# A change to a kernel

A Trainium2 kernel in Tile for eight cores. Each change is traced through the code before it is run; then its result is given, and at the end why.

## The inputs

From the reference program:

~~~python
kernel_name = 'mk_vit_tower_cls_d1_tok_img2048_r4_cd61d4'
~~~

The reference program's inputs, by name, type and shape, before any split over the cores:

~~~text
x: bfloat16 [16, 256, 64, 2]
cls_tok: bfloat16 [1, 1, 512]
L0_tok_log_dt: bfloat16 [256]
L0_tok_B_ri: bfloat16 [256, 64, 2]
L0_tok_inv_A_real: bfloat16 [256, 64]
L0_tok_A_imag: bfloat16 [256, 64]
L0_attn_gamma: bfloat16 [512]
L0_attn_beta: bfloat16 [512]
L0_attn_W_in: bfloat16 [512, 384]
L0_attn_b_in: bfloat16 [384]
L0_attn_W_out: bfloat16 [128, 512]
L0_attn_b_out: bfloat16 [512]
L0_attn_W_skip: bfloat16 [512, 512]
L0_attn_b_skip: bfloat16 [512]
L0_ffn_gate_w: bfloat16 [512, 8]
L0_ffn_w_gate: bfloat16 [8, 512, 352]
L0_ffn_w_up: bfloat16 [8, 512, 352]
L0_ffn_w_down: bfloat16 [8, 352, 512]
L0_ffn_sw_gate: bfloat16 [512, 704]
L0_ffn_sw_up: bfloat16 [512, 704]
L0_ffn_sw_down: bfloat16 [704, 512]
~~~

## The kernel

This version passes the check below. Parts that the changes do not touch are left out, as marked.

~~~python
from concourse import mybir, bass
from concourse.libnrt import PhysicalAddress, get_dma_mask_from_physical, logical_to_physical_core_id
from concourse.masks import make_identity
F32 = mybir.dt.float32
BF16 = mybir.dt.bfloat16
U32 = mybir.dt.uint32
I32 = mybir.dt.int32
ALU = mybir.AluOpType
ACTF = mybir.ActivationFunctionType
AX = mybir.AxisListType
_R = ("core_a", "core_b", "hbm")
def input_shard_spec():
# ... lines 13 to 19 left out
def kernel(tc, ins, outs):
    nc = tc.nc
    V, S, G, T = nc.vector, nc.scalar, nc.gpsimd, nc.tensor
# ... lines 23 to 26 left out
    with es:
        cp = es.enter_context(tc.sbuf_pool(name="const", bufs=1))
        wk = es.enter_context(tc.sbuf_pool(name="work", bufs=2))
        pgu = es.enter_context(tc.psum_pool(name="pgu", bufs=4))
        py_ = es.enter_context(tc.psum_pool(name="py", bufs=2))
        pm = es.enter_context(tc.psum_pool(name="pm", bufs=2))
        ts = contextlib.ExitStack()
        ats = contextlib.ExitStack()
        ap = ats.enter_context(tc.sbuf_pool(name='att', bufs=1, side="right"))
        tp = ts.enter_context(tc.sbuf_pool(name='tok', bufs=1))
        def ps(shape, dt=F32):
            return pm.tile(shape, dt, name="pm", tag="pm")
        def acc(shape, dt=F32):
            return pgu.tile(shape, dt, name="pgu", tag="pgu")
        def psy(shape, dt=F32):
            return py_.tile(shape, dt, name="py", tag="py")
        par = tp.tile([16, 4, 2, 64], BF16, name="par")
        br = tp.tile([16, 2, 64, 2], BF16, name="br")
        ldt = tp.tile([16, 2], BF16, name="ldt")
# ... lines 46 to 50 left out
        xt = tp.tile([128, 4, 128], BF16, name="xt")
        nc.sync.dma_start(out=xt[:], in_=ins["x"].rearrange("c h n r -> (c h) (n r)").rearrange("(i p) f -> p i f", p=128))
        vec = cp.tile([23, 128], BF16, name="vec")
        vrows = [("L0_attn_gamma", 0, 4), ("L0_attn_beta", 4, 8), ("L0_attn_b_in", 8, 11), ("L0_attn_b_out", 15, 19), ("L0_attn_b_skip", 19, 23)]
        for name, r0, r1 in vrows:
            nc.sync.dma_start(out=vec[r0:r1, :], in_=ins[name].rearrange("(k p) -> k p", p=128))
        nc.sync.dma_start(out=vec[11:15, :], in_=ins["cls_tok"].rearrange("a b (k p) -> (a b k) p", p=128))
        b12 = cp.tile([2, 512], BF16, name="b12")
        nc.sync.dma_start(out=b12[0:1], in_=ins["L0_attn_b_out"][:].unsqueeze(0))
        nc.sync.dma_start(out=b12[1:2], in_=ins["L0_attn_b_skip"][:].unsqueeze(0))
        ident = cp.tile([128, 128], BF16, name="ident")
        make_identity(nc, ident[:])
        mhalf = cp.tile([128, 8], F32, name="mhalf")
        G.memset(mhalf[:], -0.5)
        junk = cp.tile([128, 1], F32, name="junk")
        S.activation(junk[:], mhalf[:, 0:1], ACTF.Exp)
        win = ap.tile([128, 4, 384], BF16, name="win")
        nc.sync.dma_start(out=win[:], in_=ins["L0_attn_W_in"].rearrange("(k p) s -> p k s", p=128))
# ... lines 69 to 81 left out
        swd = cp.tile([128, 6, 512], BF16, name="swd")
        def load_expert(e):
            nc.sync.dma_start(out=wg[:, e], in_=ins["L0_ffn_w_gate"][e].rearrange("(k p) s -> p k s", p=128))
            nc.sync.dma_start(out=wu[:, e], in_=ins["L0_ffn_w_up"][e].rearrange("(k p) s -> p k s", p=128))
            nc.sync.dma_start(out=wd[:, e, 0:2], in_=ins["L0_ffn_w_down"][e, 0:256].rearrange("(k p) s -> p k s", p=128))
            nc.sync.dma_start(out=wd[32:128, e, 2], in_=ins["L0_ffn_w_down"][e, 256:352])
        for e in range(6):
            load_expert(e)
        def load_rest(z):
            for e in range(6, 8):
                for w in (wg, wu):
                    G.tensor_copy(w[0:1, e, 0, 0:1], z)
                G.tensor_copy(wd[0:1, e, 0, 0:1], z)
                G.tensor_copy(wd[32:33, e, 2, 0:1], z)
                load_expert(e)
            G.tensor_copy(swd[0:1, 0, 0:1], z)
            G.tensor_copy(swd[64:65, 5, 0:1], z)
            nc.sync.dma_start(out=swd[:, 0:5], in_=ins["L0_ffn_sw_down"][0:640, :].rearrange("(k p) s -> p k s", p=128))
            nc.sync.dma_start(out=swd[64:128, 5], in_=ins["L0_ffn_sw_down"][640:704, :])
        pP = ps([128, 5, 16], BF16)
        for k in range(2):
            T.transpose(pP[:, k], par[:, k].rearrange("g a n -> g (a n)"), ident[0:16, 0:16])
        V.tensor_copy(par[:, 2], br[:, :, :, 0])
        V.tensor_copy(par[:, 3], br[:, :, :, 1])
        ldtb = tp.tile([16, 2, 64], BF16, name="ldtb")
        S.copy(ldtb[:], ldt[:].unsqueeze(2).to_broadcast([16, 2, 64]))
        T.transpose(pP[:, 4], ldtb[:].rearrange("g a n -> g (a n)"), ident[0:16, 0:16])
        for k in range(2, 4):
            T.transpose(pP[:, k], par[:, k].rearrange("g a n -> g (a n)"), ident[0:16, 0:16])
        sm = tp.tile([128, 24, 16], F32, name="sm")
        AR, DT, AI, BR, BI, ZR, ZI, U1, ZI2, U2, DEN, Q, GR, GI, A1, A2, B1, B2, ZQ = range(19)
        f = lambda k: sm[:, k]
        S.activation(f(DT), pP[:, 4], ACTF.Exp)
        S.activation(f(AR), pP[:, 0], ACTF.Exp)
        V.tensor_copy(f(AI), pP[:, 1])
        S.copy(sm[:, BR:BI + 1], pP[:, 2:4])
        S.activation(junk[:], f(AR)[:, 0:1], ACTF.Silu)
        V.scalar_tensor_tensor(f(ZR), f(AR), -0.5, f(DT), ALU.mult, ALU.mult)
        V.scalar_tensor_tensor(f(ZI), f(AI), 0.5, f(DT), ALU.mult, ALU.mult)
        V.tensor_scalar(f(U1), f(ZR), -1.0, 1.0, ALU.mult, ALU.add)
        V.tensor_mul(f(ZI2), f(ZI), f(ZI))
        V.tensor_mul(f(U2), f(U1), f(U1))
        V.tensor_add(f(DEN), f(U2), f(ZI2))
        V.reciprocal(f(DEN), f(DEN))
        V.tensor_mul(f(ZQ), f(ZR), f(ZR))
        V.tensor_add(f(ZQ), f(ZQ), f(ZI2))
        V.tensor_scalar(f(ZQ), f(ZQ), -1.0, 1.0, ALU.mult, ALU.add)
        va = tp.tile([128, 2, 17, 16], F32, name="va")
        G.memset(va[:, 0, 0], 1.0)
        G.memset(va[:, 1, 0], 0.0)
# ... lines 132 to 189 stand in the diff
        hT = ap.tile([128, 4, 16, 32], BF16, name="hT")
        def gen_w(gh):
            gs = slice(8 * gh, 8 * gh + 8)
            cb = ct[:, :, :, gs].rearrange("p a c g -> p (a c) g").unsqueeze(1).to_broadcast([128, 4, 32, 8])
            V.tensor_tensor(w1[gh][:].rearrange("p l a c g -> p l (a c) g"), cb, v0b[:, 0, :, gs].unsqueeze(2).to_broadcast([128, 4, 32, 8]), ALU.mult)
            for a in range(2):
                V.tensor_tensor(w2[gh][:, :, 1 - a], ct[:, a, :, gs].unsqueeze(1).to_broadcast([128, 4, 16, 8]),
                                v0b[:, 2 - a, :, gs].unsqueeze(2).to_broadcast([128, 4, 16, 8]), ALU.mult)
            if gh == 1:
                V.tensor_tensor(w1[gh][:], w1[gh][:], w2[gh][:], ALU.add)
        def gen_v(gh):
            gs = slice(8 * gh, 8 * gh + 8)
            for t, src in enumerate((vab, va2)):
                for pl in range(2):
                    V.tensor_tensor(v1[gh][:, t, pl], src[:, pl, :, gs].unsqueeze(1).to_broadcast([128, 8, 16, 8]),
                                    vbb[:, t, :, gs].unsqueeze(2).to_broadcast([128, 8, 16, 8]), ALU.mult)
        def k_mm(gh):
            ws = (w1, w2) if gh == 0 else (w1,)
            pk = [acc([128, 8, 4, 16]) for _ in range(2)]
            ms = [(t, pl, w) for t in range(2) for pl in range(2) for w in ws]
            for g in range(8):
                for m, (t, pl, w) in enumerate(ms):
                    for a in range(2):
                        pa_ = slice(64 * a, 64 * a + 64)
                        T.matmul(pk[a][:, g], lhsT=v1[gh][pa_, t, pl, :, :, g],
                                 rhs=w[gh][pa_, :, pl, :, g],
                                 start=(m == 0), stop=(m == len(ms) - 1))
            for a in range(2):
# ... lines 218 to 300 stand in the diff
            for j in range(nt):
                V.max(mx[:, j], lg[:, j])
                V.max_index(ix[:, j], mx[:, j], lg[:, j])
            ixf = pool.tile([128, nt, 2], F32, name="ixf" + tag, tag="ixf" + tag)
            V.tensor_copy(ixf[:], ix[:, :, 0:2])
            m12 = pool.tile([128, nt, 2, 8], BF16, name="m12" + tag, tag="m12" + tag)
            V.tensor_tensor(m12[:], iota8[:].unsqueeze(1).unsqueeze(1).to_broadcast([128, nt, 2, 8]), ixf[:].unsqueeze(3).to_broadcast([128, nt, 2, 8]), ALU.is_equal)
            return m12, mx
        def weights(eng, lg, mx, m12, nt, pool, tag, out_):
            dl = pool.tile([128, nt, 9], F32, name="dl" + tag, tag="dl" + tag)
            tt = pool.tile([128, nt, 9], F32, name="tt" + tag, tag="tt" + tag)
            ex = pool.tile([128, nt, 9], F32, name="ex" + tag, tag="ex" + tag)
            sm_ = pool.tile([128, nt], F32, name="sm" + tag, tag="sm" + tag)
            cm = pool.tile([128, nt, 8], F32, name="cm" + tag, tag="cm" + tag)
            eng.tensor_tensor(dl[:, :, 0:8], lg, mx[:, :, 0:1].to_broadcast([128, nt, 8]), ALU.subtract)
            eng.tensor_tensor(dl[:, :, 8], mx[:, :, 1], mx[:, :, 0], ALU.subtract)
            S.activation(tt[:], dl[:], ACTF.Tanh, scale=0.5)
            eng.tensor_scalar(ex[:], tt[:], -1.0, 1.0, ALU.mult, ALU.add)
            V.reciprocal(ex[:], ex[:])
            eng.tensor_scalar(tt[:], tt[:], 1.0, None, ALU.add)
            eng.tensor_tensor(ex[:], tt[:], ex[:], ALU.mult)
            V.tensor_reduce(sm_[:], ex[:, :, 0:8], AX.X, ALU.add)
            V.reciprocal(sm_[:], sm_[:])
            eng.tensor_tensor(cm[:], ex[:, :, 8:9].to_broadcast([128, nt, 8]), m12[:, :, 1], ALU.mult)
            eng.tensor_tensor(cm[:], cm[:], m12[:, :, 0], ALU.add)
# ... lines 326 to 333 stand in the diff
        gx = small([128, 4, 8])
        lgc = small([128, 8])
        hd, hd2, hj, ht, hv = small([128, 4]), small([128, 4]), small([128, 4]), small([128, 2]), small([128, 2])
        def cls_h_mm():
            pyc = acc([128, 4])
            for o in range(4):
                for k in range(4):
                    T.matmul(pyc[:, o:o + 1], lhsT=wskip[:, k, 128 * o:128 * o + 128], rhs=x1c[:, k:k + 1], start=(k == 0), stop=False)
                T.matmul(pyc[:, o:o + 1], lhsT=wout[:, 128 * o:128 * o + 128], rhs=yc[:], start=False, stop=True)
            S.copy(h1c[:], pyc[:])
        def cls_h_add():
            for r0 in (11, 15, 19):
                G.tensor_tensor(h1c[:], h1c[:], vcol[:, r0:r0 + 4], ALU.add)
        def cls_sum(x, q):
            S.activation(hj[:], x, ACTF.Copy, accum_out=ht[:, q:q + 1])
        def cls_sum_mm(q):
            p = acc([128, 1])
            T.matmul(p[:], lhsT=mean[:], rhs=ht[:, q:q + 1], start=True, stop=True)
            S.copy(hv[:, q:q + 1], p[:])
        def cls_center():
            G.tensor_scalar(hd[:], h1c[:], hv[:, 0:1], None, ALU.subtract)
            G.tensor_tensor(hd2[:], hd[:], hd[:], ALU.mult)
        def cls_norm():
            v = hv[:, 1:2]
            G.tensor_scalar(v, v, EPS, None, ALU.add)
            G.tensor_tensor(v, v, mhalf[:, 0:1], ALU.pow)
            G.tensor_scalar(xnc[:], hd[:], v, None, ALU.mult)
            G.tensor_tensor(gx[:], gw[:], xnc[:].unsqueeze(2).to_broadcast([128, 4, 8]), ALU.mult)
            G.tensor_copy(xnT[:, :, 256], xnc[:])
        def cls_logits():
            plc = acc([128, 8])
            for k in range(4):
                T.matmul(plc[:], lhsT=onef[:], rhs=gx[:, k], start=(k == 0), stop=(k == 3))
            S.copy(lgc[:], plc[:])
        def cls_route():
            lg1 = lgc[:].unsqueeze(1)
            m12c, mxc = top2(lg1, 1, ap, "c")
            weights(V, lg1, mxc, m12c, 1, ap, "c", cwt[:])
        stri = cp.tile([128, 128], BF16, name="stri")
        G.affine_select(out=stri[:], in_=ones[:], pattern=[[1, 128]], compare_op=ALU.is_gt, fill=0.0, base=0, channel_multiplier=-1)
        iota = cp.tile([128, 128, 8], BF16, name="iota")
        G.iota(iota[:], [[1, 128], [0, 8]], base=0, channel_multiplier=0, allow_small_or_imprecise_dtypes=True)
        eoff = cp.tile([128, 8], F32, name="eoff")
        G.iota(eoff[:], [[128, 8]], base=-1, channel_multiplier=0, allow_small_or_imprecise_dtypes=True)
        tokid = cp.tile([128, 2], F32, name="tokid")
# ... lines 379 to 387 stand in the diff
        pidc = ap.tile([128, 1], F32, name="pidc")
        V.tensor_copy(pidc[:], iota8[:, bass.ds(pid_v, 1)])
        V.memset(wd[0:32, :, 2], 0.0)
        V.memset(swd[0:64, 5], 0.0)
        ts.close()
        mp = es.enter_context(tc.sbuf_pool(name='moe', bufs=1))
        x2T = ap.tile([128, 4, 512], BF16, name="x2T")
        xnT = cp.tile([128, 4, 520], BF16, name="xnT")
        xn = mp.tile([128, 4, 512], BF16, name="xn")
        t1s = cp.tile([128, 4, 512], F32, name="t1s")
        skb = ap.tile([128, 4, 512], BF16, name="skb")
        rs2i = cp.tile([128, 4], F32, name="rs2i")
        cols = lambda i: slice(128 * i, 128 * i + 128)
        ncol = lambda i: slice(128 * i + 8 * (i // 2), 128 * i + 8 * (i // 2) + 128)
        dg = ap.tile([128, 512], F32, name="dg")
        ab = ap.tile([128, 512], F32, name="ab")
        th = ap.tile([128, 512], F32, name="th")
        al = ap.tile([128, 512], F32, name="al")
        ub = ap.tile([128, 512], F32, name="ub")
        hl = ap.tile([128, 2, 256], F32, name="hl")
        pr = ap.tile([128, 2, 256], F32, name="pr")
        yT = ap.tile([128, 512], BF16, name="yT")
        hb1 = ap.tile([128, 1], F32, name="hb1")
        G.tensor_scalar(hb1[:], binc[:, 1:2], 0.5, None, ALU.mult)
        st = [ap.tile([128, 2, 6], F32, name=f"st{a}") for a in range(2)]
        mv = [ap.tile([128, 2, 2], F32, name=f"mv{a}") for a in range(2)]
        q0 = [ap.tile([128, 2], F32, name=f"q0{a}") for a in range(2)]
        q1 = [ap.tile([128, 2], F32, name=f"q1{a}") for a in range(2)]
        r0 = [ap.tile([128, 2], F32, name=f"r0{a}") for a in range(2)]
        r1 = [ap.tile([128, 2], F32, name=f"r1{a}") for a in range(2)]
        nb = [ap.tile([128, 2], F32, name=f"nb{a}") for a in range(2)]
        x2 = [ap.tile([128, 512], BF16, name=f"x2{i}") for i in range(4)]
        ph = [None, None]
        px = [None, None]
        def pre_t(a):
            ph[a] = psy([128, 2, 512], BF16)
            for j in range(2):
                for l in range(4):
                    T.transpose(ph[a][:, j, 128 * l:128 * l + 128], hT[:, l, 8 * a + 4 * j:8 * a + 4 * j + 4].rearrange("p c h -> p (c h)"), ident[:])
        def pre_s(a, js=(0, 1)):
            for j in js:
                V.bn_stats(st[a][:, j], ph[a][:, j])
            if 1 not in js:
                return
            for j in range(2):
                V.bn_aggr(mv[a][:, j], st[a][:, j])
            V.tensor_scalar(q0[a][:], mv[a][:, :, 1], 1.0 + EPS, EPS * EPS, ALU.mult, ALU.add)
            G.tensor_tensor(r0[a][:], q0[a][:], mhalf[:, 0:2], ALU.pow)
        def pre_x(a):
            V.scalar_tensor_tensor(nb[a][:], mv[a][:, :, 0], -1.0, r0[a][:], ALU.mult, ALU.mult)
            S.activation(x2[2 * a][:], ph[a][:, 0], ACTF.Identity, bias=nb[a][:, 0:1], scale=r0[a][:, 0:1])
            V.tensor_scalar(x2[2 * a + 1][:], ph[a][:, 1], mv[a][:, 1, 0:1], r0[a][:, 1:2], ALU.subtract, ALU.mult)
        def pre_xt(a):
            px[a] = [ps([128, 2, 256], BF16) for _ in range(2)]
            for j in (1, 0):
                for l in range(4):
                    T.transpose(px[a][l // 2][:, l % 2, 128 * j:128 * j + 128], x2[2 * a + j][:, 128 * l:128 * l + 128], ident[:])
        def pre_e(a, eng):
            c0 = 256 * a
            if eng is S:
                S.copy(x2T[:, 0:2, c0:c0 + 256], px[a][0][:])
            else:
                V.tensor_copy(x2T[:, 2:4, c0:c0 + 256], px[a][1][:])
        def pre_r(a):
            i0 = 2 * a
            V.tensor_scalar(q1[a][:], mv[a][:, :, 1], EPS, None, ALU.add)
            G.tensor_tensor(r1[a][:], q1[a][:], mhalf[:, 0:2], ALU.pow)
# ... lines 455 to 457 left out
        def gates_mm(a):
            c0, c1 = 256 * a, 256 * a + 256
            pg[a] = [acc([128, 256]) for _ in range(3)]
            for j in (0, 1, 2):
                for k in range(4):
                    T.matmul(pg[a][j][:], lhsT=wing[:, k, 128 * j:128 * j + 128], rhs=x2T[:, k, c0:c1], start=(k == 0), stop=(k == 3))
        def gates_a(a, which):
            c0, c1 = 256 * a, 256 * a + 256
            if 0 in which:
                S.activation(al[:, c0:c1], pg[a][0][:], ACTF.Tanh, bias=hb0[:], scale=0.5)
            if 1 in which:
                S.activation(ub[:, c0:c1], pg[a][1][:], ACTF.Identity, bias=hb1[:], scale=0.5)
            if 2 in which:
                S.activation(th[:, c0:c1], pg[a][2][:], ACTF.Tanh, bias=binc[:, 2:3], scale=1.0)
        def gates_v(cc, a):
            c0, c1 = 256 * a, 256 * a + 256
            dga, aba = dg[:, c0:c1], ab[:, c0:c1]
            V.tensor_scalar(dga, al[:, c0:c1], -0.5, 0.5, ALU.mult, ALU.add)
            V.scalar_tensor_tensor(aba, al[:, c0:c1], 1.0, ub[:, c0:c1], ALU.add, ALU.mult)
# ... lines 477 to 480 left out
            V.tensor_tensor_scan(pr[:, a], dga, pz[:, a], 0.0, ALU.mult, ALU.add)
            V.tensor_tensor_scan(hl[:, a], dga, aba, 0.0, ALU.mult, ALU.add)
            V.tensor_copy(mine[a][:, 0:8], cv(pr)[:, :, 31])
            V.tensor_copy(mine[a][:, 8:16], cv(hl)[:, :, 31])
            inc = cc.remote_dma_broadcast_einops(every[a][:, 1:9], mine[a][:], remote_sem=cc.sems[a], repeat="R p f -> S p R f")
            cc.wait_inc(cc.sems[a], inc, acquire=[every[a][:, 1:9]])
            G.tensor_tensor(al[:, c0:c1], pr[:, a], th[:, c0:c1], ALU.mult)
            G.tensor_tensor(ub[:, c0:c1], hl[:, a], th[:, c0:c1], ALU.mult)
        def skip(i):
# ... lines 490 to 492 left out
            S.activation(skb[:, i], psk[:], ACTF.Copy, scale=rs2i[:, i:i + 1])
        def carry(a):
# ... lines 495 to 497 left out
            V.tensor_copy(cde[:].rearrange("p t c q -> p (t c) q"), every[a][:].rearrange("p q f -> p f q"))
            fc = lambda z: z.rearrange("p c q -> p (c q)")
            V.tensor_tensor_scan(fc(cs[:]), fc(cde[:, 0]), fc(cde[:, 1]), 0.0, ALU.mult, ALU.add)
# ... lines 501 to 503 left out
            V.tensor_tensor(hs.rearrange("p (c h) -> p c h", h=32), al[:, c0:c1].rearrange("p (c h) -> p c h", h=32), cin[:].unsqueeze(2).to_broadcast([128, 8, 32]), ALU.mult)
            V.tensor_tensor(yT[:, c0:c1], hs, ub[:, c0:c1], ALU.add)
# ... lines 506 to 509 left out
        def h1_start(i):
            pA[i] = acc([128, 512])
            T.matmul(pA[i][:], lhsT=ones[0:2, :], rhs=b12[:], start=True, stop=False)
            for l in range(4):
                T.matmul(pA[i][:, 128 * l:128 * l + 128], lhsT=hT[:, l, 4 * i:4 * i + 4].rearrange("p c h -> p (c h)"), rhs=ident[:], start=False, stop=False)
            T.matmul(pA[i][:], lhsT=ident[:], rhs=skb[:, i], start=False, stop=False)
        def fill(n, w=256):
            warm = acc([128, w])
            for _ in range(n):
                T.matmul(warm[:], lhsT=ident[:], rhs=hT[:, 3].rearrange("p c h -> p (c h)")[:, 0:w], start=True, stop=True)
# ... lines 520 to 522 left out
        def h1_s(a):
# ... lines 524 to 529 left out
            V.tensor_scalar(rn[:, i0:i0 + 2], mv2[:, i0:i0 + 2, 1], EPS, None, ALU.add)
            G.tensor_tensor(rn[:, i0:i0 + 2], rn[:, i0:i0 + 2], mhalf[:, 0:2], ALU.pow)
        def h1_x(a):
            i0 = 2 * a
            V.scalar_tensor_tensor(nb2[:, i0:i0 + 2], mv2[:, i0:i0 + 2, 0], -1.0, rn[:, i0:i0 + 2], ALU.mult, ALU.mult)
            S.activation(xn[:, i0], pA[i0][:], ACTF.Identity, bias=nb2[:, i0:i0 + 1], scale=rn[:, i0:i0 + 1])
            V.tensor_scalar(xn[:, i0 + 1], pA[i0 + 1][:], mv2[:, i0 + 1, 0:1], rn[:, i0 + 1:i0 + 2], ALU.subtract, ALU.mult)
            for j in range(2):
                nc.sync.dma_start(out=xd[a][128 * j:128 * j + 128, :], in_=xn[:, i0 + j])
        def h1_t(a):
            i0 = 2 * a
            px[a] = [ps([128, 2, 256], BF16) for _ in range(2)]
            for j in (0, 1):
                for l in range(4):
                    T.transpose(px[a][l // 2][:, l % 2, 128 * j:128 * j + 128], xn[:, i0 + j, 128 * l:128 * l + 128], ident[:])
        def h1_e(a):
            c0 = 264 * a
            S.copy(xnT[:, 0:2, c0:c0 + 256], px[a][0][:])
            V.tensor_copy(xnT[:, 2:4, c0:c0 + 256], px[a][1][:])
        def h1_k(a):
            for i in (2 * a, 2 * a + 1):
                S.copy(t1s[:, i], pA[i][:])
# ... lines 552 to 561 left out
        class Router:
            def __init__(r, a):
                r.a = a
            def logits(r):
                a = r.a
                r.lg = cp.tile([128, 2, 8], F32, name=f"lg{a}")
                pl = ps([128, 2, 8])
# ... lines 569 to 574 left out
                V.tensor_tensor(r.mm[:], r.m12[:, :, 0], r.m12[:, :, 1], ALU.add)
            def ranks(r):
                a, mm = r.a, r.mm
                pp = ps([128, 3, 8])
                T.matmul(pp[:, 0], lhsT=stri[:], rhs=mm[:, 0], start=True, stop=True)
                T.matmul(pp[:, 1], lhsT=ones[:], rhs=mm[:, 0], start=True, stop=False)
                T.matmul(pp[:, 1], lhsT=stri[:], rhs=mm[:, 1], start=False, stop=True)
                T.matmul(pp[:, 2], lhsT=ones[:], rhs=mm[:, 0], start=True, stop=False)
                T.matmul(pp[:, 2], lhsT=ones[:], rhs=mm[:, 1], start=False, stop=True)
                r.posm = wk.tile([128, 2, 8], F32, name="posm", tag="posm")
                V.scalar_tensor_tensor(r.posm[:], pp[:, 0:2], 1.0, mm[:], ALU.add, ALU.mult)
                posb = wk.tile([128, 2, 8], BF16, name="posb", tag="posb")
                if CAP[a] < 128:
                    pk = wk.tile([128, 2, 8], F32, name="pk", tag="pk")
                    V.scalar_tensor_tensor(pk[:], r.posm[:], CAP[a] + 0.5, r.posm[:], ALU.is_lt, ALU.mult)
                    V.tensor_scalar(posb[:], pk[:], -1.0, None, ALU.add)
                else:
                    V.tensor_scalar(posb[:], r.posm[:], -1.0, None, ALU.add)
                V.tensor_scalar(cnt[:, a], pp[:, 2], 128.0 - CAP[a], None, ALU.add)
                r.posb = posb
            def onehot(r, es):
                a = r.a
                n = es.stop - es.start
                for j in range(2):
                    V.tensor_tensor(Pm[a][:, j, :, es], iota[:, :, es], r.posb[:, j, es].unsqueeze(1).to_broadcast([128, 128, n]), ALU.is_equal)
            def weigh(r):
# ... lines 601 to 606 left out
                G.tensor_copy(r.tw[:, :, :, 1], tokid[:].unsqueeze(2).to_broadcast([128, 2, 8]))
# ... lines 608 to 610 left out
                G.tensor_tensor(pq[:], r.posm[:], eoff[:].unsqueeze(1).to_broadcast([128, 2, 8]), ALU.add)
                G.tensor_tensor(px_[:], px_[:], pq[:], ALU.add)
                r.pr4 = wk.tile([128, 2, 2, 8], F32, name="pr4", tag="pr4")
                G.tensor_tensor(r.pr4[:], r.m12[:], px_[:].unsqueeze(2).to_broadcast([128, 2, 2, 8]), ALU.mult)
            def slots(r):
                a = r.a
                pw = ps([128, 8, 2])
# ... lines 618 to 621 left out
                if CAP[a] < 128:
                    V.scalar_tensor_tensor(sw[:, a], cwt[:, 0], last[:, 0:1], pw[:, :, 0], ALU.mult, ALU.add)
# ... lines 624 to 626 left out
                V.tensor_reduce(cf[:], r.pr4[:], AX.X, ALU.add)
# ... lines 628 to 630 left out
        def shared_mm(a, hc):
            c0, n = 264 * a, 257 - a
            s0_ = SCH[hc]
            new = psy if a == 0 and hc % 2 == 0 else acc
# ... lines 635 to 640 left out
            S.activation(sl[:, 0:n], p1[:], ACTF.Silu)
# ... lines 642 to 646 left out
        def gate_up(wgf, wuf, x, g):
            p1, p2 = acc([128, 3, 128]), acc([128, 3, 128])
# ... lines 649 to 654 left out
            S.activation(sl[:], f3(p1), ACTF.Silu)
            V.tensor_tensor(f3(g), f3(p2), sl[:], ALU.mult)
        def fetch(a, e):
            xr = mp.tile([128, 512], BF16, name="xr", tag="xr", bufs=4)
            G.indirect_dma_start(out=xr[:], out_offset=None, in_=xd[a][:, :], in_offset=bass.IndirectOffsetOnAxis(ap=idx[a][:, e:e + 1], axis=0))
            return xr
        def gather(a, e, xr):
            if xr is None:
                pxg = ps([128, 4, 128])
# ... lines 664 to 666 left out
            else:
                pxg = ps([128, 4, 128], BF16)
                for k in range(4):
                    T.transpose(pxg[:, k], xr[:, 128 * k:128 * k + 128], ident[:])
            xgT = wk.tile([128, 4, 128], BF16, name="xgT", tag="xgT", bufs=3)
            if CAP[a] < 128:
                S.copy(xgT[:, :, 0:127], pxg[:, :, 0:127])
                G.tensor_copy(xgT[:, :, 127], xnc[:])
            else:
                S.copy(xgT[:], pxg[:])
# ... lines 677 to 681 left out
        def down(a, e, g):
# ... lines 683 to 685 left out
            ye = mp.tile([128, 512], BF16, name="ye", tag="ye", bufs=3)
# ... lines 687 to 697 left out
        def finish(i):
# ... lines 699 to 701 left out
            for k in range(2):
                T.matmul(po[:], lhsT=ident[:], rhs=yr[i][:, k], start=False, stop=(k == 1))
            V.tensor_tensor(rcv[i][:, 0], po[:], t1s[:, i], ALU.add)
        def ship(cc, tiles):
            for arm in tc.SwitchCoreId([ET.Pool, ET.SP], n=256):
# ... lines 707 to 720 left out
        G.tensor_copy(identf[:], ident[:])
        def cls_out(crow):
            po = psy([1, 512])
            for hc in range(6):
                T.matmul(po[:], lhsT=gsh[:, hc, 256:257], rhs=swd[:, hc], start=(hc == 0), stop=False)
            T.matmul(po[:], lhsT=ones[0:8, 0:1], rhs=crow[:], start=False, stop=False)
            for k in range(4):
                T.matmul(po[:, 128 * k:128 * k + 128], lhsT=h1c[:, k:k + 1], rhs=identf[:], start=False, stop=(k == 3))
            orow = cp.tile([1, 512], BF16, name="orow")
            S.copy(orow[:], po[:])
            nc.sync.dma_start(out=out[:, 0, :].unsqueeze(0), in_=orow[:].unsqueeze(1).to_broadcast([1, 16, 512]))
        def overflow():
            ovf = mp.tile([1, 2], F32, name="ovf")
            V.tensor_reduce(ovf[:, 0:1], cnt[0:1].rearrange("p a e -> p (a e)"), AX.X, ALU.max)
            ovi = mp.tile([1, 2], I32, name="ovi")
            V.tensor_copy(ovi[:, 0:1], ovf[:, 0:1])
            nmax = nc.values_load(ovi[0:1, 0:1], min_val=0, max_val=257)
            with tc.If(nmax > 128, preferred_fallthrough_block=False):
                with tc.For_i(0, 8) as e:
                    dcol = wk.tile([128, 4], F32, name="dcol", tag="dcol")
                    V.tensor_copy(dcol[:], drop[:, :, bass.ds(e, 1)].rearrange("p i o -> p (i o)"))
                    for i in range(4):
                        g = mp.tile([128, 3, 128], BF16, name="gi", tag="gi", bufs=1)
                        ew = lambda w: (lambda k, c: w[:, bass.ds(e, 1), k, c].rearrange("p o c -> p (o c)"))
                        gate_up(ew(wg), ew(wu), lambda k: xnT[:, k, ncol(i)], g)
                        pyy = psy([128, 512])
                        for hc in range(3):
                            T.matmul(pyy[:], lhsT=g[:, hc], rhs=wd[:, bass.ds(e, 1), hc].rearrange("p o c -> p (o c)"), start=(hc == 0), stop=(hc == 2))
                        V.scalar_tensor_tensor(t1s[:, i], pyy[:], dcol[:, i:i + 1], t1s[:, i], ALU.mult, ALU.add)
        rt = [Router(0), Router(1)]
        EV, EA = V, S
        with tc.manual_schedule(engines={ET.PE, ET.DVE, ET.Activation, ET.Pool}):
            with tc.collective(replica_groups=[list(range(8))], shared_outs=[every[a][:, 1:9] for a in range(2)], sems=2) as cc:
                pre_t(0)
                pre_t(1)
                cls_h_mm()
                pre_s(0)
                pre_s(1, (0,))
                cls_h_add()
                fill(8, 512)
                pre_x(0)
                cls_sum(h1c[:], 0)
                pre_s(1, (1,))
                pre_xt(0)
                cls_sum_mm(0)
                pre_e(0, S)
                pre_e(0, V)
                cls_center()
                pre_x(1)
# ... lines 770 to 781 stand in the diff
                cls_norm()
                gates_a(1, (0, 1, 2))
# ... lines 784 to 790 stand in the diff
            carry(0)
            h1_y(0)
            skip(2)
            skip(3)
            h1_s(0)
            h1_x(0)
            fill(2)
            h1_t(0)
            h1_start(2)
            h1_start(3)
            h1_e(0)
            carry(1)
# ... lines 803 to 808 stand in the diff
            shared_mm(0, 1)
            rt[0].onehot(slice(0, 4))
            shared_v(0, 0)
            shared_v(0, 1)
            shared_mm(0, 2)
            h1_s(1)
            shared_v(0, 2)
            seq = [(a, e) for a in range(2) for e in range(8)]
            NP = 4
            xg = {}
            xr = {q: None for q in seq[0:NP]}
            xg[seq[0]] = gather(*seq[0], xr.pop(seq[0]))
            shared_mm(0, 3)
            xg[seq[1]] = gather(*seq[1], xr.pop(seq[1]))
            h1_x(1)
            rt[0].onehot(slice(4, 8))
            shared_v(0, 3)
            h1_t(1)
            h1_e(1)
            h1_k(1)
            shared_mm(0, 4)
            rt[0].weigh()
            shared_v(0, 4)
            shared_mm(0, 5)
            shared_v(0, 5)
            cls_route()
            rt[0].slots()
            gq = {}
        ats.close()
        lp = es.enter_context(tc.sbuf_pool(name='late', bufs=1, side="right"))
        rcv = [lp.tile([128, 8, 512], BF16, name=f"rcv{i}") for i in range(4)]
        def step(n):
            q = seq[n]
            gq[q] = expert_gu(q[1], xg.pop(q))
            if NP <= n + 4 < 16:
                xr[seq[n + 4]] = fetch(*seq[n + 4])
            if n + 2 < 16:
                xg[seq[n + 2]] = gather(*seq[n + 2], xr.pop(seq[n + 2]))
            if n >= 1:
                p = seq[n - 1]
                down(p[0], p[1], gq.pop(p))
        with tc.manual_schedule(engines={ET.PE, ET.DVE, ET.Activation}):
            for n in range(8):
                step(n)
                if n == 0:
                    rt[1].logits()
                if n == 1:
                    rt[1].ranks()
                    rt[1].onehot(slice(0, 8))
                if n == 2:
# ... lines 859 to 862 left out
        with tc.manual_schedule(engines={ET.PE, ET.DVE, ET.Activation}):
# ... lines 864 to 888 left out
~~~

## The check

Each version is built for the chip and then run in the instruction-level simulator with its race detector on. The run must end, and the outputs must be finite and agree with the reference within bounds. A version can fail by a data race, a semaphore race, a deadlock, NaN or inf, wrong values, a read of memory that it has not written, or a refusal by the build. The simulator fills memory that was never written with NaN and refuses most reads of bytes that still belong to an earlier tile. Tile gives a tile its slot at its first write; tiles of one tag take their slots in the order in which the code first writes them, while other ready work may be reordered; a deadlock over slots is found when the kernel is built.

## Change 1, to the kernel above

~~~diff
--- before.py
+++ after.py
@@ -132,58 +132,47 @@
         V.tensor_mul(va[:, 0, 1], f(ZQ), f(DEN))
         V.scalar_tensor_tensor(va[:, 1, 1], f(ZI), 2.0, f(DEN), ALU.mult, ALU.mult)
         def cmul(eng, o, a, b_re, b_im, J, tag):
-            t1 = tp.tile([128, 2, J, 16], F32, name="cm1" + tag, tag="cm1" + tag + str(J), bufs=2)
-            t2 = tp.tile([128, 2, J, 16], F32, name="cm2" + tag, tag="cm2" + tag + str(J), bufs=2)
-            bb = lambda z: z.unsqueeze(1).unsqueeze(1).to_broadcast([128, 2, J, 16])
-            eng.tensor_tensor(t1[:], a, bb(b_re), ALU.mult)
-            eng.tensor_tensor(t2[:], a, bb(b_im), ALU.mult)
-            eng.tensor_tensor(o[:, 0], t1[:, 0], t2[:, 1], ALU.subtract)
-            eng.tensor_tensor(o[:, 1], t1[:, 1], t2[:, 0], ALU.add)
+            t = tp.tile([128, 2, 2, J, 16], F32, name="cm" + tag, tag="cm" + tag + str(J), bufs=2)
+            for q, z in enumerate((b_re, b_im)):
+                eng.tensor_tensor(t[:, q], a, z.unsqueeze(1).unsqueeze(1).to_broadcast([128, 2, J, 16]), ALU.mult)
+            eng.tensor_tensor(o[:, 0], t[:, 0, 0], t[:, 1, 1], ALU.subtract)
+            eng.tensor_tensor(o[:, 1], t[:, 0, 1], t[:, 1, 0], ALU.add)
         vb = tp.tile([128, 2, 9, 16], F32, name="vb")
         vab = tp.tile([128, 2, 16, 16], BF16, name="vab")
         va2 = tp.tile([128, 2, 16, 16], BF16, name="va2")
         vbb = tp.tile([128, 2, 8, 16], BF16, name="vbb")
         pw_ = lambda z, k: (z[:, 0, k], z[:, 1, k])
         ET = mybir.EngineType
-        with tc.manual_schedule(engines={ET.DVE}):
-            for k in (1, 2, 4):
-                cmul(V, va[:, :, 2 * k:2 * k + 1], va[:, :, k:k + 1], *pw_(va, k), 1, "v")
-            cmul(V, vb[:, :, 1:2], va[:, :, 8:9], *pw_(va, 8), 1, "v")
-            G.tensor_copy(vb[:, :, 0], va[:, :, 0])
-            for k in (1, 2, 4):
-                cmul(V, vb[:, :, k + 1:2 * k + 1], vb[:, :, 1:k + 1], *pw_(vb, k), k, "v")
-                cmul(V, va[:, :, 2 * k + 1:4 * k], va[:, :, 1:2 * k], *pw_(va, 2 * k), 2 * k - 1, "v")
-            V.tensor_copy(vbb[:], vb[:, :, 0:8])
-            V.tensor_copy(vab[:], va[:, :, 0:16])
-            V.tensor_scalar(va2[:, 0], va[:, 1, 0:16], -1.0, None, ALU.mult)
-            V.tensor_copy(va2[:, 1], va[:, 0, 0:16])
-        G.tensor_tensor(f(Q), f(DT), f(DEN), ALU.mult)
-        G.tensor_tensor(f(A1), f(BR), f(U1), ALU.mult)
-        G.tensor_tensor(f(A2), f(BI), f(ZI), ALU.mult)
-        G.tensor_tensor(f(B1), f(BR), f(ZI), ALU.mult)
-        G.tensor_tensor(f(B2), f(BI), f(U1), ALU.mult)
-        G.tensor_tensor(f(GR), f(A1), f(A2), ALU.subtract)
-        G.tensor_tensor(f(GI), f(B1), f(B2), ALU.add)
-        v0 = tp.tile([128, 2, 4, 16], F32, name="v0")
-        G.tensor_scalar(f(Q), f(Q), 2.0, None, ALU.mult)
-        G.tensor_tensor(v0[:, 0, 0], f(GR), f(Q), ALU.mult)
-        G.tensor_tensor(v0[:, 1, 0], f(GI), f(Q), ALU.mult)
-        for k in range(3):
-            cmul(G, v0[:, :, k + 1:k + 2], v0[:, :, k:k + 1], *pw_(vb, 8), 1, "g")
-        v0b = tp.tile([128, 3, 4, 16], BF16, name="v0b")
-        G.tensor_copy(v0b[:, 0:2], v0[:])
-        G.tensor_scalar(v0b[:, 2], v0[:, 1], -1.0, None, ALU.mult)
-        pC = acc([128, 4, 2, 4, 32], BF16)
-        for i in range(4):
-            for r in range(2):
-                src = xt[:, i].rearrange("p (n r) -> p r n", r=2)[:, r]
-                for a in range(2):
-                    T.transpose(pC[64 * a:64 * a + 64, i, r].rearrange("p c h -> p (c h)"), src, ident[:])
-        ct = tp.tile([128, 2, 16, 16], BF16, name="ct")
-        for a in range(2):
-            for r in range(2):
-                S.activation(ct[64 * a:64 * a + 64, r].rearrange("p (i c) g -> p i c g", i=4),
-                             pC[64 * a:64 * a + 64, :, r, :, 16 * a:16 * a + 16], ACTF.Copy, scale=1.0 - 2.0 * r)
+        ones = cp.tile([128, 128], BF16, name="ones")
+        G.memset(ones[:], 1.0)
+        mean = cp.tile([128, 128], F32, name="mean")
+        G.memset(mean[:], 1.0 / 512)
+        onef = cp.tile([128, 128], F32, name="onef")
+        G.memset(onef[:], 1.0)
+        iota8 = cp.tile([128, 8], F32, name="iota8")
+        G.iota(iota8[:], [[1, 8]], base=0, channel_multiplier=0, allow_small_or_imprecise_dtypes=True)
+        EPS = 1e-5
+        def small(shape, dt=F32):
+            small.n += 1
+            return ap.tile(shape, dt, name=f"cl{small.n}")
+        small.n = 0
+        def allsum(x, w):
+            p = ps([128, 1])
+            j4, t = small([128, 4]), small([128, 1])
+            S.activation(j4[:], x, ACTF.Copy, accum_out=t[:])
+            T.matmul(p[:], lhsT=w[:], rhs=t[:], start=True, stop=True)
+            r = small([128, 1])
+            S.copy(r[:], p[:])
+            return r
+        def center(x):
+            m = allsum(x, mean)
+            d = small([128, 4])
+            G.tensor_scalar(d[:], x, m[:, 0:1], None, ALU.subtract)
+            d2 = small([128, 4])
+            G.tensor_tensor(d2[:], d[:], d[:], ALU.mult)
+            return d, allsum(d2[:], mean)
+        mine = [ap.tile([128, 16], F32, name=f"mine{a}") for a in range(2)]
+        every = [ap.tile([128, 9, 16], F32, name=f"every{a}") for a in range(2)]
         v1 = [tp.tile([128, 2, 2, 8, 16, 8], BF16, name=f"v1{gh}") for gh in range(2)]
         w1 = [tp.tile([128, 4, 2, 16, 8], BF16, name=f"w1{gh}") for gh in range(2)]
         w2 = [tp.tile([128, 4, 2, 16, 8], BF16, name=f"w2{gh}") for gh in range(2)]
@@ -218,83 +207,96 @@
                 h0 = a * 16 + gh * 8
                 eng = V.tensor_copy if a == 1 and gh == 1 else S.copy
                 eng(hT[:, :, :, h0:h0 + 8].rearrange("p l c g -> p g l c"), pk[a][:])
-        with tc.manual_schedule(engines={ET.DVE, ET.PE, ET.Activation}):
+        with tc.manual_schedule(engines={ET.DVE, ET.PE, ET.Activation, ET.Pool}):
+            pC = acc([128, 4, 2, 4, 32], BF16)
+            for i in range(4):
+                for r in range(2):
+                    src = xt[:, i].rearrange("p (n r) -> p r n", r=2)[:, r]
+                    for a in range(2):
+                        T.transpose(pC[64 * a:64 * a + 64, i, r].rearrange("p c h -> p (c h)"), src, ident[:])
+            ct = tp.tile([128, 2, 16, 16], BF16, name="ct")
+            for a in range(2):
+                for r in range(2):
+                    S.activation(ct[64 * a:64 * a + 64, r].rearrange("p (i c) g -> p i c g", i=4),
+                                 pC[64 * a:64 * a + 64, :, r, :, 16 * a:16 * a + 16], ACTF.Copy, scale=1.0 - 2.0 * r)
+            for k in (1, 2, 4):
+                cmul(V, va[:, :, 2 * k:2 * k + 1], va[:, :, k:k + 1], *pw_(va, k), 1, "v")
+            cmul(V, vb[:, :, 1:2], va[:, :, 8:9], *pw_(va, 8), 1, "v")
+            G.tensor_copy(vb[:, :, 0], va[:, :, 0])
+            for k in (1, 2, 4):
+                cmul(V, vb[:, :, k + 1:2 * k + 1], vb[:, :, 1:k + 1], *pw_(vb, k), k, "v")
+                cmul(V, va[:, :, 2 * k + 1:4 * k], va[:, :, 1:2 * k], *pw_(va, 2 * k), 2 * k - 1, "v")
+            V.tensor_copy(vbb[:], vb[:, :, 0:8])
+            V.tensor_copy(vab[:], va[:, :, 0:16])
+            V.tensor_scalar(va2[:, 0], va[:, 1, 0:16], -1.0, None, ALU.mult)
+            V.tensor_copy(va2[:, 1], va[:, 0, 0:16])
+            pv = ps([128, 24], BF16)
+            T.transpose(pv[:, 0:23], vec[:], ident[0:23, 0:23])
+            vcol = cp.tile([128, 23], F32, name="vcol")
+            S.copy(vcol[:], pv[:, 0:23])
+            betab = cp.tile([128, 4], BF16, name="betab")
+            S.copy(betab[:], pv[:, 4:8])
+            G.tensor_tensor(f(Q), f(DT), f(DEN), ALU.mult)
+            G.tensor_tensor(f(A1), f(BR), f(U1), ALU.mult)
+            G.tensor_tensor(f(A2), f(BI), f(ZI), ALU.mult)
+            G.tensor_tensor(f(B1), f(BR), f(ZI), ALU.mult)
+            G.tensor_tensor(f(B2), f(BI), f(U1), ALU.mult)
+            G.tensor_tensor(f(GR), f(A1), f(A2), ALU.subtract)
+            G.tensor_tensor(f(GI), f(B1), f(B2), ALU.add)
+            v0 = tp.tile([128, 2, 4, 16], F32, name="v0")
+            G.tensor_scalar(f(Q), f(Q), 2.0, None, ALU.mult)
+            G.tensor_tensor(v0[:, 0, 0], f(GR), f(Q), ALU.mult)
+            G.tensor_tensor(v0[:, 1, 0], f(GI), f(Q), ALU.mult)
+            clsc = vcol[:, 11:15]
+            d, v = center(clsc)
+            q = small([128, 2])
+            G.tensor_scalar(q[:, 0:1], v[:], 1.0 + EPS, EPS * EPS, ALU.mult, ALU.add)
+            G.tensor_scalar(q[:, 1:2], v[:], EPS, None, ALU.add)
+            rq = small([128, 2])
+            G.tensor_tensor(rq[:], q[:], mhalf[:, 0:2], ALU.pow)
+            x2c = small([128, 4], BF16)
+            x1c = small([128, 4], BF16)
+            G.tensor_scalar(x2c[:], d[:], rq[:, 0:1], None, ALU.mult)
+            G.tensor_scalar(x1c[:], d[:], rq[:, 1:2], None, ALU.mult)
+            pbi = ps([128, 3])
+            for j in range(3):
+                for k in range(4):
+                    T.matmul(pbi[:, j:j + 1], lhsT=win[:, k, 128 * j:128 * j + 128], rhs=betab[:, k:k + 1], start=(k == 0), stop=(k == 3))
+            binc = cp.tile([128, 3], F32, name="binc")
+            S.copy(binc[:], pbi[:])
+            G.tensor_tensor(binc[:], binc[:], vcol[:, 8:11], ALU.add)
+            hb0 = cp.tile([128, 1], F32, name="hb0")
+            G.tensor_scalar(hb0[:], binc[:, 0:1], 0.5, None, ALU.mult)
+            wing = win
+            for k in range(4):
+                S.activation(wing[:, k], win[:, k], ACTF.Copy, scale=vcol[:, k:k + 1])
+            pgc = ps([128, 3])
+            for j in range(3):
+                for k in range(4):
+                    T.matmul(pgc[:, j:j + 1], lhsT=wing[:, k, 128 * j:128 * j + 128], rhs=x2c[:, k:k + 1], start=(k == 0), stop=(k == 3))
+            gc = small([128, 4])
+            S.activation(gc[:, 0:1], pgc[:, 0:1], ACTF.Tanh, bias=hb0[:], scale=0.5)
+            S.activation(gc[:, 1:2], pgc[:, 1:2], ACTF.Identity, bias=binc[:, 1:2], scale=1.0)
+            S.activation(gc[:, 2:3], pgc[:, 2:3], ACTF.Tanh, bias=binc[:, 2:3], scale=1.0)
+            for k in range(3):
+                cmul(G, v0[:, :, k + 1:k + 2], v0[:, :, k:k + 1], *pw_(vb, 8), 1, "g")
+            v0b = tp.tile([128, 3, 4, 16], BF16, name="v0b")
+            G.tensor_copy(v0b[:, 0:2], v0[:])
+            G.tensor_scalar(v0b[:, 2], v0[:, 1], -1.0, None, ALU.mult)
+            G.tensor_scalar(gc[:, 0:1], gc[:, 0:1], 0.5, 0.5, ALU.mult, ALU.add)
+            s0 = small([128, 1])
+            G.tensor_tensor(s0[:], gc[:, 0:1], gc[:, 1:2], ALU.mult)
+            yc = small([128, 1], BF16)
+            G.tensor_tensor(yc[:], s0[:], gc[:, 2:3], ALU.mult)
+            for a in range(2):
+                G.memset(every[a][:, 0, 0:8], 0.0)
+                G.tensor_copy(every[a][:, 0, 8:16], s0[:].to_broadcast([128, 8]))
             gen_v(0)
             gen_w(0)
             k_mm(0)
             gen_v(1)
             gen_w(1)
             k_mm(1)
-        pv = ps([128, 24], BF16)
-        T.transpose(pv[:, 0:23], vec[:], ident[0:23, 0:23])
-        vcol = cp.tile([128, 23], F32, name="vcol")
-        S.copy(vcol[:], pv[:, 0:23])
-        betab = cp.tile([128, 4], BF16, name="betab")
-        S.copy(betab[:], pv[:, 4:8])
-        pbi = ps([128, 3])
-        for j in range(3):
-            for k in range(4):
-                T.matmul(pbi[:, j:j + 1], lhsT=win[:, k, 128 * j:128 * j + 128], rhs=betab[:, k:k + 1], start=(k == 0), stop=(k == 3))
-        binc = cp.tile([128, 3], F32, name="binc")
-        S.copy(binc[:], pbi[:])
-        G.tensor_tensor(binc[:], binc[:], vcol[:, 8:11], ALU.add)
-        hb0 = cp.tile([128, 1], F32, name="hb0")
-        G.tensor_scalar(hb0[:], binc[:, 0:1], 0.5, None, ALU.mult)
-        wing = win
-        for k in range(4):
-            S.activation(wing[:, k], win[:, k], ACTF.Copy, scale=vcol[:, k:k + 1])
-        ones = cp.tile([128, 128], BF16, name="ones")
-        G.memset(ones[:], 1.0)
-        mean = cp.tile([128, 128], F32, name="mean")
-        G.memset(mean[:], 1.0 / 512)
-        onef = cp.tile([128, 128], F32, name="onef")
-        G.memset(onef[:], 1.0)
-        iota8 = cp.tile([128, 8], F32, name="iota8")
-        G.iota(iota8[:], [[1, 8]], base=0, channel_multiplier=0, allow_small_or_imprecise_dtypes=True)
-        EPS = 1e-5
-        def small(shape, dt=F32):
-            small.n += 1
-            return ap.tile(shape, dt, name=f"cl{small.n}")
-        small.n = 0
-        def allsum(x, w):
-            p = ps([128, 1])
-            j4, t = small([128, 4]), small([128, 1])
-            S.activation(j4[:], x, ACTF.Copy, accum_out=t[:])
-            T.matmul(p[:], lhsT=w[:], rhs=t[:], start=True, stop=True)
-            r = small([128, 1])
-            S.copy(r[:], p[:])
-            return r
-        def center(x):
-            m = allsum(x, mean)
-            d = small([128, 4])
-            G.tensor_scalar(d[:], x, m[:, 0:1], None, ALU.subtract)
-            d2 = small([128, 4])
-            G.tensor_tensor(d2[:], d[:], d[:], ALU.mult)
-            return d, allsum(d2[:], mean)
-        clsc = vcol[:, 11:15]
-        d, v = center(clsc)
-        q = small([128, 2])
-        G.tensor_scalar(q[:, 0:1], v[:], 1.0 + EPS, EPS * EPS, ALU.mult, ALU.add)
-        G.tensor_scalar(q[:, 1:2], v[:], EPS, None, ALU.add)
-        rq = small([128, 2])
-        G.tensor_tensor(rq[:], q[:], mhalf[:, 0:2], ALU.pow)
-        x2c = small([128, 4], BF16)
-        x1c = small([128, 4], BF16)
-        G.tensor_scalar(x2c[:], d[:], rq[:, 0:1], None, ALU.mult)
-        G.tensor_scalar(x1c[:], d[:], rq[:, 1:2], None, ALU.mult)
-        pgc = ps([128, 3])
-        for j in range(3):
-            for k in range(4):
-                T.matmul(pgc[:, j:j + 1], lhsT=wing[:, k, 128 * j:128 * j + 128], rhs=x2c[:, k:k + 1], start=(k == 0), stop=(k == 3))
-        gc = small([128, 4])
-        S.activation(gc[:, 0:1], pgc[:, 0:1], ACTF.Tanh, bias=hb0[:], scale=0.5)
-        S.activation(gc[:, 1:2], pgc[:, 1:2], ACTF.Identity, bias=binc[:, 1:2], scale=1.0)
-        S.activation(gc[:, 2:3], pgc[:, 2:3], ACTF.Tanh, bias=binc[:, 2:3], scale=1.0)
-        G.tensor_scalar(gc[:, 0:1], gc[:, 0:1], 0.5, 0.5, ALU.mult, ALU.add)
-        s0 = small([128, 1])
-        G.tensor_tensor(s0[:], gc[:, 0:1], gc[:, 1:2], ALU.mult)
-        yc = small([128, 1], BF16)
-        G.tensor_tensor(yc[:], s0[:], gc[:, 2:3], ALU.mult)
         def top2(lg, nt, pool, tag):
             mx = pool.tile([128, nt, 8], F32, name="mx" + tag, tag="mx" + tag)
             ix = pool.tile([128, nt, 8], U32, name="ix" + tag, tag="ix" + tag)
@@ -326,8 +328,6 @@
             eng.tensor_tensor(out_, cm[:], sm_[:].unsqueeze(2).to_broadcast([128, nt, 8]), ALU.mult)
         CH = (0, 128, 224)
         SCH = (0, 128, 256, 384, 512, 576)
-        mine = [ap.tile([128, 16], F32, name=f"mine{a}") for a in range(2)]
-        every = [ap.tile([128, 9, 16], F32, name=f"every{a}") for a in range(2)]
         cwt = cp.tile([128, 1, 8], F32, name="cwt")
         h1c = cp.tile([128, 4], F32, name="h1c")
         xnc = cp.tile([128, 4], BF16, name="xnc")
@@ -379,9 +379,6 @@
         G.iota(tokid[:], [[128, 2]], base=0, channel_multiplier=1, allow_small_or_imprecise_dtypes=True)
         pz = ap.tile([128, 2, 256], F32, name="pz")
         G.memset(pz[:], 0.0)
-        for a in range(2):
-            G.memset(every[a][:, 0, 0:8], 0.0)
-            G.tensor_copy(every[a][:, 0, 8:16], s0[:].to_broadcast([128, 8]))
         last = cp.tile([128, 1], F32, name="last")
         G.affine_select(out=last[:], in_=mean[:, 0:1], pattern=[[0, 1]], compare_op=ALU.is_gt, fill=0.0, base=-126, channel_multiplier=1)
         G.tensor_scalar(last[:], last[:], 512.0, None, ALU.mult)
@@ -770,12 +767,15 @@
                 cls_sum(hd2[:], 1)
                 pre_r(0)
                 pre_r(1)
+                fill(4)
                 gates_mm(0)
                 gates_a(0, (0, 1))
+                fill(3)
                 pre_xt(1)
                 pre_e(1, S)
                 pre_e(1, V)
                 gates_a(0, (2,))
+                fill(3)
                 gates_mm(1)
                 cls_sum_mm(1)
                 gates_v(cc, 0)
@@ -784,7 +784,6 @@
                 gates_v(cc, 1)
             skip(0)
             skip(1)
-            cls_logits()
             h1_start(0)
             h1_start(1)
             fill(4)
@@ -803,6 +802,7 @@
             load_rest(every[1][0:1, 1, 0:1])
             rt[0].logits()
             h1_y(1)
+            cls_logits()
             h1_k(0)
             shared_mm(0, 0)
             rt[0].ranks()
~~~

### Trace

1. Hunks, in order.
 - (a) `cmul`: `t1`, `t2` become one tile `t` of [128,2,2,J,16], tag `"cm"+tag+str(J)`, bufs=2.
 - (b) The DVE-only block, the `v0` chain, `pC` (tag pgu) and `ct` are removed here. `ones`, `mean`, `onef`, `iota8`, `EPS`, `small`, `allsum`, `center`, `mine`, `every` move up.
 - (c) The next block gains `ET.Pool` and takes in `pC`, `ct`, the power chains, the cls chain (tag pm: `pv`, two `allsum` tiles, `pbi`, `pgc`), the `v0` chain and the writes of `every[a][:, 0]`.
 - (d) The old places of those lines are deleted.
 - (e) `fill(4)`, `fill(3)`, `fill(3)` are added around the gates (tag pgu, 4 slots).
 - (f) `cls_logits()` moves from after `skip(1)` to between `h1_y(1)` and `h1_k(0)` (tag pgu).

2. `cmul` arithmetic. `t[:, q]` is [128,2,J,16], equal to `a` and the broadcast. `t[:,0]` = b_re·(a_re, a_im) and `t[:,1]` = b_im·(a_re, a_im). Then `o[:, 0]` = b_re·a_re − b_im·a_im, and `o[:, 1]` = `t[:,0,1]` + `t[:,1,0]` = b_re·a_im + b_im·a_re. Both are right.
 Trips: k=1 gives J=1 for `vb[:, :, 2:3]` and `va[:, :, 3:4]`; k=2 gives J=2 for `vb` 3:5 and J=3 for `va` 5:8; k=4 gives J=4 for `vb` 5:9 and J=7 for `va` 9:16. Indices 1, 2, 4 and 8 of `va` come from the first k loop together with `va[:, :, 1]`. One tile replaces two of half its size, so space does not grow.

3. Moved names: is any read before its write? `gen_w` reads `ct` and `v0b`, but it is called only after both are assigned in the block. `center` uses `mean`, whose `G.memset` is now earlier. `hb0` and `binc` are written before `gc` reads them. `EPS` and `mhalf` exist. `pz`, `last` and `tokid` stay later, and `last` still reads `mean` after its memset. No name is missing.

4. `win` is scaled in place through `wing = win`. The `pbi` matmuls read the unscaled `win` with `betab`, and come before `S.activation(wing[:, k], win[:, k], ...)`. `pgc` comes after. The old order is kept, and Tile makes the write wait for the earlier read, so the values hold.

5. Operand legality in the enlarged block. The PSUM rule of the Trainium skill is that GpSimd cannot touch PSUM. Pool reads `vcol`, `m` and `v` (copied out by `S.copy`), `gc` (written by ScalarE into SBUF), `sm`, `va`, `vb` and `v0`. All are SBUF tiles. Closed.

6. Slots in the first block with four engines in written order. Tag pm has 2 slots: `pP` was read earlier; `pv` is read by two `S.copy`; each `allsum` tile is read by its own `S.copy`; then `pbi`, then `pgc`. Each has its last reader written before the tile two later is first written, so no engine stands behind a later line.
 Tag pgu has 4 slots: `pC`, `pk` of gh=0 (2), `pk` of gh=1 (2). The fifth tile needs `pC`'s slot, whose readers, the `ct` activations, are written before. No cycle. Cross-engine order such as `G.tensor_copy(vb[:, :, 0], ...)` against `V.tensor_copy(vbb...)` is also forward only.

7. `every[a][:, 0]` is written in the first block; the broadcast targets `every[a][:, 1:9]`. `carry` reads all nine rows afterwards. The tile is not re-created at the old place, so the bytes survive.

8. Added fills: could they starve the gate tiles? `fill` takes one pgu tile `warm`, writes it on PE and has no reader, so it is free when its matmuls end. Order of pgu tiles: W(4), g00, g01, g02, W(3), W(3), g10, g11, g12, then `p` of `cls_sum_mm(1)`.
 At the first W(3) the three g0 tiles are live, which makes four with it. `gates_a(0, (2,))` is written before the second W(3), so all g0 tiles have been read by then. At g12 the live ones are g10..g12 and the second W(3). `p` takes the one slot that g10..g12 do not hold, as `gates_a(1, ...)` has not yet been written. Every waiter depends on an earlier line only. `hT` and `ident` are long since written. The fills close.

9. `cls_logits()` at its new place. Data: `gx` comes from `cls_norm()`, written earlier; `lgc` is read by `cls_route()`, written later. Data order holds. Slots: `plc = acc([128, 8])` needs a pgu slot, so who holds the four?
 - `h1_start(0)` and `h1_start(1)`: `pA[i] = acc([128, 512])` gives `pA[0]`, `pA[1]`.
 - `fill(4)` and `fill(2)`: tiles that come free by themselves.
 - `h1_start(2)` and `h1_start(3)`: `pA[2]`, `pA[3]`.
 A `[128, 512]` F32 tile is 2 KiB per partition, one whole bank, and each tile has its own slot. `pgu` is declared with `bufs=4`. After `h1_start(3)` the four slots hold `pA[0..3]`.

10. When does any `pA` end? `h1_x(0)` reads `pA[0]` and `pA[1]`, but the last reader is `h1_k(0)`: `S.copy(t1s[:, i], pA[i][:])` for i = 0, 1. For `pA[2]` and `pA[3]` the reads of `h1_x(1)` and `h1_k(1)` come much later. The written order is now `h1_y(1)`, `cls_logits()`, `h1_k(0)`. At the first matmul of `plc` all four tiles still have a reader written after it.

11. Could ScalarE run `h1_k(0)` first and free a slot? The lines stand within `tc.manual_schedule(engines={ET.PE, ET.DVE, ET.Activation, ET.Pool})`, which holds until before `ats.close()`, so ScalarE keeps written order. `cls_logits` ends with `S.copy(lgc[:], plc[:])`, ahead of the two `S.copy` of `h1_k(0)`. That copy waits for the `plc` matmuls on PE; these wait for the release of `pA[0]` or `pA[1]`; that release waits for `h1_k(0)`, which stands behind the copy of `lgc`. This is a closed cycle. Tile's in-order first writes in one tag give no way round it either.

12. Do left-out lines free a slot? The body of `h1_y` is not printed, but it cannot end `pA[0]` before the printed `h1_k(0)` reads it. `skip`'s tile is not printed; it could only occupy more. Lines between `load_rest` and `h1_y(1)` are printed in the hunk: `rt[0].logits()` takes `ps`. At the old place, after `skip(1)` and before `h1_start(0)`, no `pA` was live, so `plc` had room. `shared_mm(0, 0)` after `h1_k(0)` gets its acc slot from `pA[0]` and `pA[1]`, which confirms the count of four.

13. Forecast: hunks (a) to (e) hold. Hunk (f) asks for a fifth live tile in a pool of four, on every schedule, with the only freeing reader queued behind the consumer of that tile. The build's slot search should find the deadlock before the simulator runs anything.

Verdict before the run: it deadlocks (chance of passing: 3 in 100).

### Result

The version deadlocked.

~~~text
concourse.bass_interp.DeadlockException: Deadlock detected!
Tile pgu_1080 (needed by I-1081, InstMatmult from kernel.py::366) is waiting for a slot of tag 'pgu' (without tag= or offset=, a tile's tag is its name) of pool 'pgu' (bufs=4); all of that tag's slots are held by pgu_1011, pgu_1018, pgu_945, pgu_952.
If the tiles on a line above must be live at the same time, raise bufs= for their tag or give some of them another tag.
Core 0, ins I-1082, InstMatmult from kernel.py::366 deadlocked waiting for instruction I-1081, InstMatmult from kernel.py::366 to start in instruction I-1082
Core 0, ins I-1083, InstMatmult from kernel.py::366 deadlocked waiting for instruction I-1082, InstMatmult from kernel.py::366 to start in instruction I-1083
Core 0, ins I-1085, InstTensorCopy from kernel.py::367 deadlocked waiting for instruction I-1084, InstMatmult from kernel.py::366 to complete in instruction I-1085
Core 0, ins I-1086, InstTensorCopy from kernel.py::548 deadlocked waiting for instruction I-1085, InstTensorCopy from kernel.py::367 to start in instruction I-1086
Core 0, ins I-1087, InstTensorCopy from kernel.py::548 deadlocked waiting for instruction I-1086, InstTensorCopy from kernel.py::548 to start in instruction I-1087
Core 0, ins I-1090, InstMatmult from kernel.py::634 deadlocked waiting for instruction I-1084, InstMatmult from kernel.py::366 to start in instruction I-1090
Core 0, ins I-1091, InstMatmult from kernel.py::634 deadlocked waiting for instruction I-1090, InstMatmult from kernel.py::634 to start in instruction I-1091
Core 0, ins I-1092, InstMatmult from kernel.py::634 deadlocked waiting for instruction I-1091, InstMatmult from kernel.py::634 to start in instruction I-1092
Core 0, ins I-1093, InstMatmult from kernel.py::634 deadlocked waiting for instruction I-1092, InstMatmult fro
~~~

## Trying a fix

Steps 9 to 11 found this. `pgu_1080` is `plc`, the four holders are `pA[0..3]`, and I-1085 is its copy to `lgc`, ahead of I-1086 and I-1087 of `h1_k(0)`. The repair puts `cls_logits()` behind those releasing copies, which keeps the intended later place.

~~~diff
--- before.py
+++ after.py
@@ -803,6 +803,6 @@
             rt[0].logits()
             h1_y(1)
+            h1_k(0)
             cls_logits()
-            h1_k(0)
             shared_mm(0, 0)
             rt[0].ranks()
~~~

The two copies of `h1_k(0)` no longer wait for `plc`, and they end the last uses of `pA[0]` and `pA[1]`. `plc` then takes one freed slot, and its own copy releases it before `shared_mm(0, 1)` likely needs two `pgu` tiles beside `pA[2]` and `pA[3]`. `cls_route()` still follows. No tile is added. The remaining risk is a fault elsewhere in the large first hunks that the failed build hid. Chance of passing: 90 in 100.

The patched version passed the check.

The pass confirms that `plc` gets a slot once `h1_k(0)` stands first; the patched version was not run on a chip. The patch cures the fault and keeps the late call; it gives up only starting `cls_logits()` before those copies. By the printed lines, just before `h1_start(2)` was another place. The two tiles of `shared_mm(0, 1)` rested on left-out lines. The pass does not prove each hunk alone.

## Why change 1 failed

The deciding rule comes from the message: the first write of a tile whose tag is full waits for a release. A manual schedule then keeps the release from coming first when its reader is written behind, on the same engine, kept in written order by that schedule, an instruction that waits for that tile. Before the change the call stood ahead of `h1_start(0)`, when no `pA` tile was live.

On a chip. The build stops while the instructions are being ordered, so no program exists and nothing reaches a chip.

The trace in hindsight. The forecast was right, with the real cause. Steps 9 to 11 decided it. Step 8 has a false sentence: "At g12 the live ones are g10..g12 and the second W(3)". The second W(3) has no reader, so it is free once its matmuls end; three tiles are live. Its conclusion about `p` stands. The three g0 tiles that it calls live at the first W(3) are an upper bound: `gates_a(0, (0, 1))` is written before that fill, so only the third still has a reader to come. Step 12 rests on the left-out body of `h1_y`, but only on what it cannot do, since `h1_k(0)` reads `pA[0]` later. Its last sentence is false: for `shared_mm(0, 0)` the line `new = psy if a == 0 and hc % 2 == 0 else acc` picks `psy`, so that call does not confirm the count of four `pgu` slots; `bufs=4` gives that count. In step 13 "on every schedule" is too wide: it holds only where ScalarE keeps its written order, since the copies of `h1_k(0)` need nothing from `plc`. The message settles the doubt about left-out holders: four tiles hold the tag. The patched version keeps the new fills and the enlarged first block, so they passed the check together with the moved call.

To carry over. When a call that takes a pool tile is moved within a manual schedule, count the tiles of that tag still live at the new place. If they fill all its slots, check that a reader that frees one does not stand, on an engine kept in written order, behind an instruction that waits for the new tile.
